# A change to a kernel

A Trainium2 kernel in raw Bass. Each change is traced through the code before it is run; then its result is given, and at the end why.

## The inputs

From the reference program:

~~~python
kernel_name = 'mk_flamingo_gated_d1_seqx_r4_ed6da2'
~~~

The reference program's inputs, by name, type and shape:

~~~text
x: float32 [8, 512, 512]
ctx_2048: float32 [8, 1601, 512]
g_xattn: float32 [1]
g_ffn: float32 [1]
L0_xattn_wq: float32 [512, 512]
L0_xattn_bq: float32 [512]
L0_xattn_wkv: float32 [1024, 512]
L0_xattn_bkv: float32 [1024]
L0_xattn_wp: float32 [512, 512]
L0_xattn_bp: float32 [512]
L0_ffn_gate_w: float32 [32, 512]
L0_ffn_gate_bias: float32 [32]
L0_ffn_w1: float32 [32, 512, 256]
L0_ffn_w2: float32 [32, 256, 512]
L0_ffn_w3: float32 [32, 512, 256]
L0_ffn_shared_gate: float32 [512, 512]
L0_ffn_shared_up: float32 [512, 512]
L0_ffn_shared_down: float32 [512, 512]
~~~

## The kernel

This version passes the check below. Parts that the changes do not touch are left out, as marked.

~~~python
from contextlib import ExitStack
import concourse.bass as bass
from concourse import mybir
FP32, FP16, BF16, I32, U32 = (mybir.dt.float32, mybir.dt.float16, mybir.dt.bfloat16,
                              mybir.dt.int32, mybir.dt.uint32)
ALU = mybir.AluOpType
ACT = mybir.ActivationFunctionType
X_AXIS = mybir.AxisListType.X
B, N, D = 8, 512, 512
M = 1601
HEADS, DH = 16, 32
P = 128
TT = N // P
DC = D // P
KT = (M + P - 1) // P
GROUPS, GH = 4, 4
PIECES = 4
PIECE = [M // PIECES + (1 if i < M % PIECES else 0) for i in range(PIECES)]
PIECE_AT = [sum(PIECE[:i]) for i in range(PIECES)]
E, TOPK, EGROUPS, EPG, CAP, F, FS = 32, 4, 4, 8, 128, 256, 512
TOK = B * N
FSC, FC = FS // P, F // P
KSPLIT = 3 * DH
SCALE = 1.0 / float(DH) ** 0.5
EPS = 1e-5
ROUND = 12582912.0
CT_SLOTS = 3
V_EARLY = min(6, (KT - 1) // 2)
SBANKS = 2
V_LATE = SBANKS
HEADS_AT = 2
POOL_STEPS = [[kt for kt in range(KT) if kt not in (4, 8, KT - 1)] for g in range(GROUPS - 1)] + [[1, 4, 7, 10]]
POOL_PER = sum(len(s) for s in POOL_STEPS)
NBANKS = 4
VAR_AT = 5
UN = 4
AHEAD = UN - 1
HALF = D // 2
DMA = 16
SETUP_SPARES = -(4 * DC + 2) % NBANKS
def rows(t):
    return min(P, M - t * P)
def prep_tiles(g, step=None):
    score_max = [("max", g, j, qt, i) for j in range(GH) for qt in range(TT) for i in range(PIECES)]
    at = [[] for _ in range(KT)]
    at[0] = [("q", g)] + [("k", g, i) for i in range(PIECES // 2)]
    at[1] = [("k", g, i) for i in range(PIECES // 2, PIECES)]
    first, last = 3, KT - 2
    per = -(-len(score_max) // (last - first))
    for s in range(first, last):
        at[s] = score_max[(s - first) * per:(s - first + 1) * per]
    at[last] = [("maxT", g)]
    return at[step] if step is not None else [t for s in at for t in s]
def adds_before(g, kt):
    return sum(len(s) for s in POOL_STEPS[:g]) + POOL_STEPS[g].index(kt)
def first_keys():
    return [key for key in prep_tiles(0) if key[0] == "k"]
def first_queries():
    left = [("v", t) for t in range(V_EARLY, KT - V_LATE)]
    return prep_tiles(0)[0:1] + left + [key for key in prep_tiles(0)[1:] if key[0] != "k"]
def values_after(t):
    return t // 2 - 1 if t % 2 == 0 and 0 <= t // 2 - 1 < V_EARLY else None
def setup_order():
    return ([("wqT", c) for c in range(DC)] + [("wpT", c) for c in range(DC)]
            + [("wkT", c) for c in range(DC)] + [("wvT", c) for c in range(DC)]
            + [("gateT",), ("swp",)] + [("spare", i) for i in range(SETUP_SPARES)])
def batch_order():
    order = []
    for t in range(KT):
        order.append(("ctxT", t))
        if values_after(t) is not None:
            order.append(("v", values_after(t)))
    order += first_keys()
# ... lines 74 to 87 left out
    order += [("down", t) for t in range(TT)]
    return order + [("spare", i) for i in range(-len(order) % NBANKS)]
def batch_spares():
    return sum(key[0] == "spare" for key in batch_order())
def expert_order():
    order = [("hgT", 0)]
    for u in range(UN):
        order += [("eg", u), ("eu", u)] + ([("hgT", u + 1)] if u + 1 < UN else []) + [("ey", u)]
    return order
class Ring:
    def __init__(self):
        self.n, self.base, self.per, at = {}, {}, {}, 0
        for stage, order, times in (("setup", setup_order(), 1), ("batch", batch_order(), B),
                                    ("expert", expert_order(), E // UN)):
            assert len(order) % NBANKS == 0 and len(set(order)) == len(order)
            for i, key in enumerate(order):
                self.n[(stage,) + key] = i
            self.base[stage], self.per[stage] = at // NBANKS, len(order) // NBANKS
            at += len(order) * times
    def bank(self, *key):
        return self.n[key] % NBANKS
    def done(self, it, *key):
        stage = key[0]
        k = self.base[stage] + self.n[key] // NBANKS + 1
        return k if stage == "setup" else it * self.per[stage] + k
class Steps:
    def __init__(self, engine, sem, wait_carrier=None):
        self.engine, self.sem, self.wait_carrier = engine, sem, wait_carrier
        self.base, self.k, self.it, self.per = 0, 0, None, 0
    def mark(self, instruction):
        self.k += 1
        instruction.then_inc(self.sem, 1)
    def value(self):
        return self.base + self.k if self.it is None else self.it * self.per + (self.base + self.k)
    def settle(self):
        self.engine.wait_ge(self.sem, self.value())
    def carry_wait(self):
        self.engine.sem_inc(self.wait_carrier, 1)
    def enter(self, it, per):
        self.base, self.k, self.it, self.per = self.base + self.k, 0, it, per
    def leave(self, times):
        assert self.k <= self.per, (self.k, self.per)
        self.settle()
        if self.k < self.per:
            self.engine.sem_inc(self.sem, self.per - self.k)
        self.base, self.k, self.it = self.base + self.per * times, 0, None
def build(nc, x, ctx_in, g_xattn, g_ffn, wq, bq, wkv, bkv, wp, bp, gate_w, gate_bias, w1, w2, w3,
          shared_gate, shared_up, shared_down, out):
    x_v = x.rearrange("b (t p) d -> b p t d", p=P)
    out_v = out[0:TOK, :].rearrange("(b t p) d -> b p t d", p=P, t=TT)
    h_scr = nc.dram_tensor("h_rows", [TOK + CAP, D], FP32).ap()
    h_v = h_scr[0:TOK, :].rearrange("(b t p) d -> b p t d", p=P, t=TT)
    slot_scr = nc.dram_tensor("slot_rows", [CAP * E, 2], FP32).ap()
    slot_v = slot_scr.rearrange("(c e) w -> c e w", e=E)
    w1_v = w1.rearrange("e (c p) f -> e p c f", p=P)
    w3_v = w3.rearrange("e (c p) f -> e p c f", p=P)
    w2_v = w2.rearrange("e (c p) d -> e p c d", p=P)
    max_scr = nc.dram_tensor("max_rows", [2, GH * TT, P], FP16).ap()
    ring = Ring()
    ctx = ExitStack()
    with ctx:
        def sb(name, shape, dt):
            return ctx.enter_context(nc.sbuf_tensor(name, shape, dt))
        def sem(name):
            return ctx.enter_context(nc.semaphore(name))
# ... lines 153 to 241 left out
        def part(buf, first, count, pattern, **sizes):
            return buf[:, first:first + count, :].rearrange(pattern, **sizes)
        w_len = DC * F
        homes = [c[:, 0:6 * w_len].bitcast(FP32) for c in (ctx_hi_flat, ctx_lo_flat)]
# ... lines 246 to 256 left out
        s_ps = [ctx.enter_context(nc.psum_tensor(f"s_ps{j}", [P, 512], FP32)) for j in range(SBANKS)]
        r_ps = [ctx.enter_context(nc.psum_tensor(f"r_ps{i}", [P, 512], FP32)) for i in range(NBANKS)]
        o_ps = ctx.enter_context(nc.psum_tensor("o_ps", [P, 512], FP32))
        sum_ps = ctx.enter_context(nc.psum_tensor("sum_ps", [P, 512], FP32))
# ... lines 261 to 323 left out
        def full(eng, it, *key):
            k = ring.bank(*key)
            eng.wait_ge(bank_full[k], ring.done(it, *key))
            return r_ps[k]
        def free_of(*key):
            return bank_free[ring.bank(*key)]
        @block.sync
        def _(sp):
# ... lines 332 to 338 left out
            for dst, src in ((bp_row, bp), (bv_row, bkv[D:2 * D]), (gbias, gate_bias)):
                sp.dma_start(dst[:, :], src.rearrange("(o n) -> o n", o=1).to_broadcast([P, src.shape[0]])
                             ).then_inc(small_in, DMA)
            for i, g_ in enumerate((g_xattn, g_ffn)):
                sp.dma_start(tanhs[:, i:i + 1], g_.rearrange("(o n) -> o n", o=1).to_broadcast([P, 1])
                             ).then_inc(small_in, DMA)
            sp.dma_start(gate_raw[:, :], gate_w).then_inc(small_in, DMA)
            sp.wait_ge(w_int_ready, 1)
            sp.dma_start(probs[:, 0], w_v["wk"]).then_inc(raw_w_in[0], DMA)
            sp.wait_ge(w_int_ready, 2)
            sp.dma_start(probs[:, 1], w_v["wv"]).then_inc(raw_w_in[1], DMA)
            sp.dma_start(su[:, :, :], shared_up.rearrange("(c p) n -> p c n", p=P)).then_inc(shared_in, DMA)
            sp.dma_start(sd[:, :, :], shared_down.rearrange("(c p) n -> p c n", p=P)).then_inc(shared_in, DMA)
            sp.wait_ge(consts_ready, 1)
            sp.dma_start(out[TOK:TOK + CAP, :], zero_rows[:, :]).then_inc(rows_init, DMA)
            sp.dma_start(h_scr[TOK:TOK + CAP, :], zero_rows[:, :]).then_inc(rows_init, DMA)
            sp.dma_start(slot_v, slot_init[:, :, :]).then_inc(rows_init, DMA)
            with sp.Fori(0, B) as b:
                for t in range(KT):
                    if t == CT_SLOTS:
                        sp.wait_ge(h_out, b * DMA + DMA)
                        sp.wait_ge(out_written, b * DMA + DMA)
                        sp.dma_start(xin[:, :, :], x_v[b]).then_inc(x_in, DMA)
                    if t >= CT_SLOTS:
                        key = ("batch", "ctxT", t - CT_SLOTS)
                        sp.wait_ge(bank_full[ring.bank(*key)], ring.done(b, *key))
                    sp.dma_start(ctx_raw[0:rows(t), t % CT_SLOTS, :],
                                 ctx_in.rearrange("b m d -> b m d")[b, t * P:t * P + rows(t), :]
                                 ).then_inc(ctx_raw_in[t % CT_SLOTS], DMA)
                def stack_queries(g, r):
                    sp.wait_ge(q_split, b * GROUPS + g + 1)
                    for j in range(GH):
                        src = slice(j * DH, (j + 1) * DH)
                        for k, part in enumerate((q_hi, q_hi, q_lo)):
                            sp.dma_start(q_stack[k * DH:(k + 1) * DH, r, j, :], part[src, :]).then_inc(stack_in, DMA)
                def stack_keys(g, r):
                    sp.wait_ge(k_split, b * GROUPS + g + 1)
                    for j in range(GH):
                        src = slice(j * DH, (j + 1) * DH)
                        for k, part in enumerate((k_hi, k_lo, k_hi)):
                            sp.dma_start(k_stack[k * DH:(k + 1) * DH, r, j, :], part[src, :]).then_inc(stack_in, DMA)
                for g in range(GROUPS):
                    r = g % 2
                    if g == 0:
                        stack_keys(g, r)
                        stack_queries(g, r)
                    else:
                        stack_queries(g, r)
                        stack_keys(g, r)
# ... lines 388 to 390 left out
                    sp.dma_start(q_stack[KSPLIT:KSPLIT + 1, r, :, :].rearrange("o j n -> o (j n)"),
                                 max_scr[r].rearrange("(o a) n -> o (a n)", o=1)).then_inc(max_in, DMA)
                sp.wait_ge(acc_summed, b * GROUPS + GROUPS)
                sp.dma_start(sg[:, :, :], shared_gate.rearrange("(c p) n -> p c n", p=P)).then_inc(sg_in, DMA)
                sp.wait_ge(h_ready, b + 1)
                sp.dma_start(h_v[b], work[:, :, :]).then_inc(h_out, DMA)
            sp.wait_ge(rows_init, 3 * DMA)
            def expert_weights_in(e, u):
                sp.dma_start(e_w1[u], w1_v[e]).then_inc(e_w_in[u], DMA)
                sp.dma_start(e_w3[u], w3_v[e]).then_inc(e_w_in[u], DMA)
                sp.dma_start(e_w2[u], w2_v[e]).then_inc(e_w_in[u], DMA)
            for u in range(UN):
                if u == UN - 1:
                    sp.wait_ge(route_ready, B)
                expert_weights_in(u, u)
            sp.wait_ge(slots_written, B * TT * TOPK * DMA)
            sp.dma_start(e_slots[:, :, :], slot_v).then_inc(e_slots_in, DMA)
            with sp.Fori(1, E // UN) as it:
                for u in range(UN):
                    key = ("expert", "ey", u)
                    sp.wait_ge(bank_full[ring.bank(*key)], it * ring.per["expert"] + ring.done(0, *key) - ring.per["expert"])
                    expert_weights_in(it * UN + u, u)
        @block.tensor
        def _(pe):
            def open_tile(it, *key):
                k = ring.bank(*key)
                pe.wait_ge(bank_free[k], ring.done(it, *key))
                return r_ps[k]
            def close(last, *key):
                last.then_inc(bank_full[ring.bank(*key)], 1)
            pe.wait_ge(consts_ready, 1)
            for w, name in enumerate(("wqT", "wpT")):
                pe.wait_ge(w_int_ready, w + 1)
                for c in range(DC):
                    ps = open_tile(0, "setup", name, c)[:, :].bitcast(BF16)
# ... lines 426 to 432 left out
                    for r in range(4):
                        last = nc.tensor.transpose(ps[:, r * P:(r + 1) * P], probs[:, w, r, c * P:(c + 1) * P], ident[:, :])
                    close(last, "setup", name, c)
            pe.wait_ge(small_in, 8 * DMA)
            ps = open_tile(0, "setup", "gateT")
            for c in range(DC):
                last = nc.tensor.transpose(ps[:, c * E:(c + 1) * E], gate_raw[:, c * P:(c + 1) * P], ident[0:E, 0:E])
            close(last, "setup", "gateT")
            ps = open_tile(0, "setup", "swp")
            for r in range(4):
                last = nc.tensor.matmul(ps[:, r * P:(r + 1) * P], swp[:, r:r + 1].to_broadcast([P, P]), ident[:, :],
                                        start=True, stop=True)
            close(last, "setup", "swp")
            for i in range(SETUP_SPARES):
                ps = open_tile(0, "setup", "spare", i)
                close(nc.tensor.matmul(ps[0:DH, 0:DH], ones[:, :], ones[:, :], start=True, stop=True), "setup", "spare", i)
            pe.wait_ge(shared_in, 2 * DMA)
            with pe.Fori(0, B) as b:
                def int_transposes(name):
                    for c in range(DC):
                        ps = open_tile(b, "batch", name, c)[:, :].bitcast(BF16)
                        for t in range(TT):
                            last = nc.tensor.transpose(ps[:, t * P:(t + 1) * P], q_int[:, t, c * P:(c + 1) * P], identb[:, :])
                        close(last, "batch", name, c)
                def values(t):
                    pe.wait_ge(ctx_lo_ready, b * KT + t + 1)
                    w = rows(t)
                    ps = open_tile(b, "batch", "v", t)
                    n = 0
                    for a, wt in ((ctx_hi, wkv_hi), (ctx_lo, wkv_hi), (ctx_hi, wkv_lo)):
                        for c in range(DC):
                            last = nc.tensor.matmul(ps[0:w, :], a[:, c, t * P:t * P + w], wt[:, 1, c, :],
                                                    start=(n == 0), stop=(n == 3 * DC - 1))
                            n += 1
                    close(last, "batch", "v", t)
                def late_value(i, n):
                    t = KT - V_LATE + i
                    a, wt = ((ctx_hi, wkv_hi), (ctx_lo, wkv_hi), (ctx_hi, wkv_lo))[n // DC]
                    w, c = rows(t), n % DC
                    last = nc.tensor.matmul(s_ps[i][0:w, :], a[:, c, t * P:t * P + w], wt[:, 1, c, :],
                                            start=(n == 0), stop=(n == 3 * DC - 1))
                    if n == 3 * DC - 1:
                        last.then_inc(late_v_ready, 1)
                def prep(key):
                    kind, g = key[0], key[1]
                    if kind == "v":
                        values(key[1])
                        return
                    r = g % 2
                    ps = open_tile(b, "batch", *key)
# ... lines 483 to 494 left out
                    elif kind == "max":
# ... lines 496 to 499 left out
                        last = nc.tensor.matmul(ps[:, 0:w], q_stack[0:KSPLIT, r, j, qt * P:(qt + 1) * P],
                                                k_stack[0:KSPLIT, r, j, at:at + w], start=True, stop=True)
                    else:
                        pe.wait_ge(row_max_ready, b * GROUPS + g + 1)
                        last = nc.tensor.transpose(ps[0:GH * TT, 0:P], row_max[:, :], ident[:, :])
                    close(last, "batch", *key)
                def scores_of(g, kt, j):
                    w = rows(kt)
                    if kt == 0 and j == 0:
                        pe.wait_ge(max_in, b * GROUPS * DMA + (g + 1) * DMA)
                    pe.wait_ge(probs_ready, b * GROUPS * KT * GH + (g * KT + kt) * GH + j + 1)
                    nc.tensor.matmul(s_ps[j % SBANKS][0:w, :], k_stack[:, g % 2, j, kt * P:kt * P + w],
                                     q_stack[:, g % 2, j, :], start=True, stop=True).then_inc(scores_ready, 1)
                def weighted(g, kt, is_v):
# ... lines 514 to 520 left out
                    half = (g * KT + kt) % 2
                    dst = o_ps if is_v else sum_ps
                    for j in range(GH):
                        h = g * GH + j
                        lhs = v_sb[0:w, kt, h * DH:(h + 1) * DH] if is_v else ones[0:w, :]
                        last = nc.tensor.matmul(dst[j * DH:(j + 1) * DH, :], lhs, probs[0:w, half, j, :],
                                                start=(kt == (0 if is_v else first_sums)), stop=(is_v and kt == KT - 1))
                    if is_v == (kt in POOL_STEPS[g]):
                        last.then_inc(probs_used, 1)
                def accumulated_sums(g):
                    pe.wait_ge(probs_added, b * POOL_PER * GH + (adds_before(g, POOL_STEPS[g][-1]) + 1) * GH)
                    for j in range(GH):
                        last = nc.tensor.matmul(sum_ps[j * DH:(j + 1) * DH, :], ones[:, :], prob_acc[:, j, :],
                                                start=False, stop=True)
                    last.then_inc(acc_summed, 1)
                def heads_out(g):
                    pe.wait_ge(heads_copied, b * GROUPS + g + 2)
                    pe.wait_ge(sums_copied, b * GROUPS + g + 2)
                    ps = open_tile(b, "batch", "oT", g)
                    for t in range(TT):
                        last = nc.tensor.transpose(ps[:, t * P:(t + 1) * P], oT_sb[:, t * P:(t + 1) * P], ident[:, :])
                    close(last, "batch", "oT", g)
                    ps = open_tile(b, "batch", "sumT", g)
                    for t in range(TT):
                        last = nc.tensor.matmul(ps[:, t * GH:(t + 1) * GH], sum_sb[:, t * P:(t + 1) * P],
                                                ident[:, ::DH], start=True, stop=True)
                    close(last, "batch", "sumT", g)
                for t in range(KT):
# ... lines 549 to 555 left out
                    close(last, "batch", "ctxT", t)
                    if values_after(t) is not None:
                        values(values_after(t))
                pe.wait_ge(ctx_lo_ready, b * KT + KT)
# ... lines 560 to 576 left out
                for g in range(GROUPS):
                    for kt in range(KT):
                        tiles = prep_tiles(g + 1, kt) if g + 1 < GROUPS else []
                        for j in range(GH):
                            if j == SBANKS and kt:
# ... lines 582 to 635 left out
                for t in range(TT):
                    for u in range(t + 1):
                        last = nc.tensor.matmul(ps[:, t * E:(t + 1) * E], tri[:, :] if u == t else onesb[:, :],
                                                chosen[:, u, :], start=(u == 0), stop=(u == t))
                close(last, "batch", "cum")
                ps = open_tile(b, "batch", "total")
                for t in range(TT):
                    last = nc.tensor.matmul(ps[:, 0:E], onesb[:, :], chosen[:, t, :], start=(t == 0), stop=(t == TT - 1))
                close(last, "batch", "total")
                pe.wait_ge(act_ready, b * FSC + FSC)
                for t in range(TT):
                    ps = open_tile(b, "batch", "down", t)
                    for f in range(FSC):
                        last = nc.tensor.matmul(ps[:, :], actT[:, f, t * P:(t + 1) * P], sd[:, f, :],
                                                start=(f == 0), stop=(f == FSC - 1))
                    close(last, "batch", "down", t)
                for i in range(batch_spares()):
                    ps = open_tile(b, "batch", "spare", i)
                    close(nc.tensor.matmul(ps[0:DH, 0:DH], ones[:, :], ones[:, :], start=True, stop=True), "batch", "spare", i)
            with pe.Fori(0, E // UN) as it:
                def rows_transposed(u):
                    pe.wait_ge(e_rows_in[u], it * DMA + DMA)
                    ps = open_tile(it, "expert", "hgT", u)
                    for c in range(DC):
                        last = nc.tensor.transpose(ps[:, c * P:(c + 1) * P], e_rows[u][:, c * P:(c + 1) * P], ident[:, :])
                    close(last, "expert", "hgT", u)
                rows_transposed(0)
                for u in range(UN):
                    pe.wait_ge(e_w_in[u], it * 3 * DMA + 3 * DMA)
                    pe.wait_ge(free_of("expert", "hgT", u), ring.done(it, "expert", "hgT", u) + 1)
                    for name, wt in (("eg", e_w1), ("eu", e_w3)):
                        ps = open_tile(it, "expert", name, u)
                        for f in range(FC):
                            for c in range(DC):
                                last = nc.tensor.matmul(ps[:, f * P:(f + 1) * P], wt[u][:, c, f * P:(f + 1) * P],
                                                        e_rowsT[:, u % 2, c, :], start=(c == 0), stop=(c == DC - 1))
                        close(last, "expert", name, u)
# ... lines 673 to 681 left out
        def _(act):
            step = Steps(act, act_step)
            act.wait_ge(small_in, 8 * DMA)
            nc.scalar.activation(tanhs[:, :], tanhs[:, :], ACT.Tanh).then_inc(tanh_ready, 1)
            for w, name in enumerate(("wqT", "wpT")):
                dst = (wqT, wpT)[w]
                for c in range(DC):
                    ps = full(act, 0, "setup", name, c)[:, :].bitcast(BF16)
                    nc.scalar.copy(dst[:, c, :], ps[:, 0:D]).then_inc(free_of("setup", name, c), 1)
            for w, name in enumerate(("wkT", "wvT")):
                for c in range(DC):
                    ps = full(act, 0, "setup", name, c)
                    nc.scalar.copy(wkv_hi[:, w, c, :], ps[:, :]).then_inc(hi_ready, 1)
            ps = full(act, 0, "setup", "gateT")
            nc.scalar.copy(gateT[:, :, :].rearrange("p c e -> p (c e)"), ps[:, 0:DC * E]).then_inc(free_of("setup", "gateT"), 1)
            act.sem_inc(probs_ready, SBANKS)
            act.sem_inc(heads_copied, 1)
            act.sem_inc(sums_copied, 1)
            hi_setup = 2 * DC
            hi_per = KT + GROUPS * PIECES
            with act.Fori(0, B) as b:
                step.enter(b, 8)
                def int_copies(name):
                    for c in range(DC):
                        ps = full(act, b, "batch", name, c)[:, :].bitcast(BF16)
                        nc.scalar.copy(qT_int[:, c, :], ps[:, 0:N]).then_inc(evac_act, 1)
                        act.wait_ge(evac_act, b * (2 * DC + 1) + (c + 1 if name == "xT" else DC + 1 + c + 1))
                        act.sem_inc(free_of("batch", name, c), 1)
                def prep(key):
                    kind, g = key[0], key[1]
                    if kind == "k":
                        at, w = PIECE_AT[key[2]], PIECE[key[2]]
                        if key[2] == 0 and (g > 0):
                            act.wait_ge(stack_in, b * GROUPS * 24 * DMA + g * 24 * DMA)
                        ps = full(act, b, "batch", *key)
                        nc.scalar.activation(k_hi[:, at:at + w], ps[:, 0:w], ACT.Identity,
                                             bias=bk_col[:, g:g + 1]).then_inc(hi_ready, 1)
                    elif kind == "maxT":
                        ps = full(act, b, "batch", *key)
                        nc.scalar.mul(max_row[:, :], ps[0:GH * TT, 0:P], -1.0).then_inc(max_row_ready, 1)
                        act.wait_ge(max_row_ready, b * GROUPS + g + 1)
                        act.sem_inc(free_of("batch", *key), 1)
                def exps(g, kt):
                    w = rows(kt)
                    half = (g * KT + kt) % 2
                    act.wait_ge(probs_used, b * GROUPS * KT + g * KT + kt + 1)
                    for j in range(GH):
                        act.wait_ge(scores_ready, b * GROUPS * KT * GH + (g * KT + kt) * GH + j + 1)
                        n = g * KT + kt - 2
                        if n >= 0 and n % KT in POOL_STEPS[n // KT]:
                            act.wait_ge(probs_added, b * POOL_PER * GH + adds_before(n // KT, n % KT) * GH + j + 1)
                        nc.scalar.activation(probs[0:w, half, j, :], s_ps[j % SBANKS][0:w, :], ACT.Exp).then_inc(probs_ready, 1)
                def copy_heads(g):
                    act.wait_ge(probs_used, b * GROUPS * KT + (g + 1) * KT + 2)
                    nc.scalar.copy(oT_sb[:, :], o_ps[:, :]).then_inc(heads_copied, 1)
                def copy_sums(g):
                    act.wait_ge(acc_summed, b * GROUPS + g + 1)
                    nc.scalar.copy(sum_sb[:, :], sum_ps[:, :]).then_inc(sums_copied, 1)
# ... lines 740 to 752 left out
                act.wait_ge(evac_act, b * (2 * DC + 1) + DC + 1)
                act.sem_inc(free_of("batch", "sx"), 1)
                for key in first_queries():
                    prep(key)
# ... lines 757 to 767 left out
                act.wait_ge(var_ready, b * 2 + 2)
                nc.scalar.activation(std[:, :], mv[:, :, 1], ACT.Sqrt, bias=eps[:, :]).then_inc(std_ready, 1)
                for c in range(DC):
                    ps = full(act, b, "batch", "hT", c)
                    nc.scalar.copy(hT[:, c, :], ps[:, :]).then_inc(free_of("batch", "hT", c), 1)
                ps = full(act, b, "batch", "logits")
                nc.scalar.activation(scores[:, :, :].rearrange("p t e -> p (t e)"), ps[:, 0:TT * E],
                                     ACT.Sigmoid).then_inc(scores_sig, 1)
                act.wait_ge(scores_sig, b + 1)
                act.sem_inc(free_of("batch", "logits"), 1)
                for f in range(FSC):
                    ps = full(act, b, "batch", "gate", f)
                    if f:
                        act.wait_ge(act_ready, b * FSC + f)
                    nc.scalar.activation(sig[:, :], ps[:, :], ACT.Sigmoid).then_inc(sig_ready, 1)
                act.wait_ge(out_ready, b + 1)
                nc.scalar.dma_start(out_v[b], xin[:, :, :]).then_inc(out_written, DMA)
                step.leave(B)
            with act.Fori(0, E // UN) as it:
                def copy_rows(u):
                    ps = full(act, it, "expert", "hgT", u)
                    nc.scalar.copy(e_rowsT[:, u % 2, :, :].rearrange("p c n -> p (c n)"), ps[:, :]
                                   ).then_inc(free_of("expert", "hgT", u), 1)
                copy_rows(0)
                for u in range(UN):
                    ps = full(act, it, "expert", "eg", u)
                    nc.scalar.activation(e_sig[:, :], ps[:, 0:FC * P], ACT.Sigmoid).then_inc(e_sig_ready, 1)
                    if u + 1 < UN:
                        copy_rows(u + 1)
        @block.vector
        def _(dve):
            step = Steps(dve, dve_step, dve_wait_carrier)
            V = nc.vector
            def row_scales(src, scale_out):
                step.mark(V.tensor_reduce(out=amax[:, :], in_=src[:, :, :], op=ALU.max, axis=X_AXIS, apply_absolute_value=True))
                step.settle()
                step.mark(V.tensor_scalar(scale_out[:, :], amax[:, :], 1.0 / 127.0, 1e-8, ALU.mult, ALU.max))
                step.settle()
                step.mark(V.reciprocal(inv[:, :], scale_out[:, :]))
                step.settle()
            def quantise_rows(src, tiles):
                for t in tiles:
                    step.mark(V.tensor_scalar(src[:, t, :], src[:, t, :], inv[:, t:t + 1], 127.0, ALU.mult, ALU.min))
                step.settle()
                for t in tiles:
                    step.mark(V.tensor_scalar(src[:, t, :], src[:, t, :], -127.0, ROUND, ALU.max, ALU.add))
                step.settle()
                for t in tiles:
                    last = V.tensor_scalar(q_int[:, t, :], src[:, t, :], ROUND, None, ALU.subtract)
                    if t < TT - 1:
                        step.mark(last)
                return last
            def quantise(src, scale_out):
                row_scales(src, scale_out)
                return quantise_rows(src, range(TT))
            for k in range(NBANKS):
                dve.sem_inc(bank_free[k], 1)
            dve.sem_inc(probs_used, 2)
            dve.sem_inc(h_out, DMA)
            dve.sem_inc(out_written, DMA)
            step.mark(V.memset(carry[:, :], 0.0))
            step.mark(V.memset(gsum[:, :, :], -3.0e38))
# ... lines 830 to 835 left out
                quantise(probs[:, w], scale).then_inc(w_int_ready, 1)
            for w, name in enumerate(("wkT", "wvT")):
                for c in range(DC):
                    ps = full(dve, 0, "setup", name, c)
                    dve.wait_ge(hi_ready, w * DC + c + 1)
                    V.tensor_tensor(wkv_lo[:, w, c, :], ps[:, :], wkv_hi[:, w, c, :], ALU.subtract
                                    ).then_inc(free_of("setup", name, c), 1)
            dve.wait_ge(tanh_ready, 1)
            dve.wait_ge(rows_init, 3 * DMA)
            ps = full(dve, 0, "setup", "swp")
            V.tensor_scalar(swp_row[:, :], ps[:, :], tanhs[:, 0:1], None, ALU.mult).then_inc(free_of("setup", "swp"), 1)
            for i in range(SETUP_SPARES):
                full(dve, 0, "setup", "spare", i)
                dve.sem_inc(free_of("setup", "spare", i), 1)
            step.mark(V.tensor_scalar(bq_col[:, :], bq_col[:, :], SCALE, None, ALU.mult))
            V.tensor_scalar(bp_row[:, :], bp_row[:, :], tanhs[:, 0:1], None, ALU.mult).then_inc(row_consts_ready, 1)
            hi_setup, hi_per = 2 * DC, KT + GROUPS * PIECES
            with dve.Fori(0, B) as b:
                step.enter(b, 400)
                def variances():
                    for t in range(TT):
                        step.mark(V.bn_stats(stats[:, t, :], xin[:, t, :]))
                    step.settle()
                    step.carry_wait()
                    for t in range(TT):
                        last = V.bn_aggr(mv[:, t, :], stats[:, t, :])
                        if t < TT - 1:
                            step.mark(last)
                    last.then_inc(var_ready, 1)
                def inverse_std(n):
                    dve.wait_ge(std_ready, b * 2 + n)
                    step.mark(V.reciprocal(rstd[:, :], std[:, :]))
                    step.settle()
                def normalised(t):
                    return V.tensor_scalar(work[:, t, :], xin[:, t, :], mv[:, t, 0:1], rstd[:, t:t + 1],
                                           ALU.subtract, ALU.mult)
                def x_part(t):
# ... lines 873 to 890 left out
                def prep(key):
                    kind, g = key[0], key[1]
                    if kind == "v":
                        value_tile(key[1])
                        return
                    if kind == "q":
                        if g:
# ... lines 898 to 907 left out
                    elif kind == "k":
# ... lines 909 to 915 left out
                        if i == PIECES - 1:
                            dve.wait_ge(free_of("batch", *key), ring.done(b, "batch", *key) + 1)
                            dve.sem_inc(k_split, 1)
                    elif kind == "max":
                        j, qt, i = key[2:]
# ... lines 921 to 941 left out
                def value_tile(t):
                    w = rows(t)
                    ps = full(dve, b, "batch", "v", t)
                    V.tensor_tensor(v_sb[0:w, t, :], ps[0:w, :], bv_row[0:w, :], ALU.add).then_inc(free_of("batch", "v", t), 1)
                for t in range(KT):
# ... lines 947 to 952 left out
                    dve.wait_ge(ctx_lo_ready, b * KT + t + 1)
                    dve.sem_inc(free_of("batch", "ctxT", t), 1)
                    if values_after(t) is not None:
                        value_tile(values_after(t))
                    x_part(t)
# ... lines 958 to 1034 left out
                def expert_masks():
# ... lines 1036 to 1040 left out
                    step.settle()
                    with nc.allow_low_precision("counts of 0 and 1") if hasattr(nc, "allow_low_precision") else ExitStack():
                        V.tensor_reduce(out=chosen[:, :, :], in_=onehot[:, :, :, :].rearrange("p t k e -> p t e k"),
                                        op=ALU.add, axis=X_AXIS).then_inc(chosen_ready, 1)
# ... lines 1045 to 1048 left out
                def expert_weights():
# ... lines 1050 to 1052 left out
                    step.settle()
                    step.mark(V.tensor_scalar(wsum[:, :], wsum[:, :], 1e-20, None, ALU.add))
                    step.settle()
                    step.mark(V.reciprocal(wrec[:, :], wsum[:, :]))
# ... lines 1057 to 1061 left out
                def swiglu(f):
                    dve.wait_ge(sig_ready, b * FSC + f + 1)
                    pg = r_ps[ring.bank("batch", "gate", f)]
                    V.tensor_tensor(gsil[:, :], pg[:, :], sig[:, :], ALU.mult).then_inc(free_of("batch", "gate", f), 1)
                    dve.wait_ge(free_of("batch", "gate", f), ring.done(b, "batch", "gate", f) + 1)
                    pu = full(dve, b, "batch", "up", f)
                    V.tensor_tensor(actT[:, f, :], pu[:, :], gsil[:, :], ALU.mult).then_inc(act_ready, 1)
                    dve.wait_ge(act_ready, b * FSC + f + 1)
                    dve.sem_inc(free_of("batch", "up", f), 1)
                for f, part in enumerate((scores_in_groups, best_groups_and_experts, expert_masks, expert_weights)):
                    swiglu(f)
# ... lines 1073 to 1079 left out
                def add_shared(t):
                    ps = full(dve, b, "batch", "down", t)
                    V.scalar_tensor_tensor(out=xin[:, t, :], in0=ps[:, :], scalar=tanhs[:, 1:2], in1=xin[:, t, :],
                                           op0=ALU.mult, op1=ALU.add).then_inc(free_of("batch", "down", t), 1)
# ... lines 1084 to 1086 left out
                step.settle()
                add_shared(0)
                step.mark(V.tensor_reduce(out=pos[:, :, :], in_=picked[:, :, :, :], op=ALU.add, axis=X_AXIS))
                step.settle()
                add_shared(1)
                step.mark(V.tensor_scalar(over[:, :, :], pos[:, :, :], float(CAP), float(2 * E * CAP), ALU.is_ge, ALU.mult))
                step.mark(V.scalar_tensor_tensor(out=slotf[:, :, :], in0=pos[:, :, :], scalar=float(E), in1=eidxf[:, :, :],
                                                 op0=ALU.mult, op1=ALU.add))
                step.settle()
                V.tensor_tensor(slot[:, :, :], slotf[:, :, :], over[:, :, :], ALU.add).then_inc(route_ready, 1)
                for t in range(2, TT):
                    add_shared(t)
                dve.wait_ge(free_of("batch", "down", TT - 1), ring.done(b, "batch", "down", TT - 1) + 1)
                dve.sem_inc(out_ready, 1)
                for i in range(batch_spares()):
                    full(dve, b, "batch", "spare", i)
                    dve.sem_inc(free_of("batch", "spare", i), 1)
                step.leave(B)
            def weight_of(it, u):
                return e_slots[:, it * UN + u, 1:2]
            for it in range(E // UN):
                for u in range(UN):
                    dve.wait_ge(e_sig_ready, it * UN + u + 1)
                    pg = r_ps[ring.bank("expert", "eg", u)]
                    key = ("expert", "eg", u)
                    V.tensor_tensor(e_gsil[:, :], pg[:, 0:FC * P], e_sig[:, :], ALU.mult).then_inc(free_of(*key), 1)
                    dve.wait_ge(free_of(*key), ring.done(it, *key) + 1)
                    pu = full(dve, it, "expert", "eu", u)
                    V.tensor_tensor(e_act[:, u % 2, :, :].rearrange("p f n -> p (f n)"), pu[:, 0:FC * P], e_gsil[:, :], ALU.mult
                                    ).then_inc(e_act_ready, 1)
                    dve.wait_ge(e_act_ready, it * UN + u + 1)
                    dve.sem_inc(free_of("expert", "eu", u), 1)
                    dve.wait_ge(e_slots_in, DMA)
                    e = it * UN + u
                    if e >= 2:
# ... lines 1122 to 1126 left out
                    dve.wait_ge(e_y_ready, it * UN + u + 1)
                    dve.sem_inc(free_of("expert", "ey", u), 1)
        @block.gpsimd
        def _(pool):
            step = Steps(pool, pool_step, pool_wait_carrier)
            G = nc.gpsimd
            for m in (ident, identb):
                step.mark(G.memset(m[:, :], 0.0))
            for m, v in ((onesb, 1.0), (ones, 1.0), (tri, 1.0), (eps, EPS), (zero_rows, 0.0), (slot_init, 0.0)):
                ap = m[:, :, :] if m is slot_init else m[:, :]
                step.mark(G.memset(ap, v))
            step.mark(G.iota(lane[:, :], [[1, E]], base=0, channel_multiplier=0, allow_small_or_imprecise_dtypes=True))
            step.settle()
            for m in (ident, identb):
                step.mark(G.affine_select(out=m[:, :], in_=m[:, :], compare_op=ALU.not_equal, fill=1.0, base=0,
                                          pattern=[[-1, P]], channel_multiplier=1))
            step.mark(G.affine_select(out=tri[:, :], in_=tri[:, :], compare_op=ALU.is_gt, fill=0.0, base=0,
                                      pattern=[[1, P]], channel_multiplier=-1))
            step.mark(G.iota(slot_init[:, :, 0].bitcast(I32), [[0, E]], base=TOK, channel_multiplier=1))
            step.settle()
            pool.sem_inc(consts_ready, 1)
            pool.sem_inc(payload_free, 1)
            step.mark(G.iota(token[:, :, :], [[P, TT], [0, TOPK]], base=0, channel_multiplier=1,
                             allow_small_or_imprecise_dtypes=True))
            pool.wait_ge(row_consts_ready, 1)
            pool.wait_ge(rows_init, 3 * DMA)
            with pool.Fori(0, B) as b:
                step.enter(b, 8)
                pool.wait_ge(q_int_ready, b * 2 + 1)
                for t in range(TT):
                    last = G.tensor_tensor(xin[:, t, :], xin[:, t, :], bp_row[:, :], ALU.add)
                    if t < TT - 1:
                        step.mark(last)
                last.then_inc(x_biased, 1)
                for g in range(GROUPS):
                    for kt in POOL_STEPS[g]:
                        half, n = (g * KT + kt) % 2, adds_before(g, kt)
                        first = kt == POOL_STEPS[g][0]
                        if first:
                            pool.wait_ge(acc_summed, b * GROUPS + g)
                        for j in range(GH):
                            pool.wait_ge(probs_ready, b * GROUPS * KT * GH + (g * KT + kt) * GH + SBANKS + j + 1)
                            if first:
                                step.carry_wait()
                                last = G.tensor_copy(prob_acc[:, j, :], probs[:, half, j, :])
                            else:
                                pool.wait_ge(probs_added, b * POOL_PER * GH + (n - 1) * GH + j + 1)
                                last = G.tensor_tensor(prob_acc[:, j, :], prob_acc[:, j, :], probs[:, half, j, :],
                                                       ALU.add)
                            last.then_inc(probs_added, 1)
                pool.wait_ge(payload_free, b + 1)
                step.settle()
                step.carry_wait()
                step.mark(G.tensor_copy(payload_i[:, :, :, 0], token[:, :, :]))
                step.settle()
                step.carry_wait()
                step.mark(G.tensor_scalar(token[:, :, :], token[:, :, :], float(N), None, ALU.add))
                pool.wait_ge(route_ready, b + 1)
                step.carry_wait()
                for t in range(TT):
                    for k in range(TOPK):
                        G.indirect_dma_start(out=slot_scr, out_offset=bass.IndirectOffsetOnAxis(ap=slot[:, t, k:k + 1], axis=0),
                                             in_=payload[:, t, k, :], in_offset=None, bounds_check=E * CAP - 1,
                                             oob_is_err=False).then_inc(slots_written, DMA)
                pool.wait_ge(slots_written, b * TT * TOPK * DMA + TT * TOPK * DMA)
                pool.sem_inc(payload_free, 1)
                step.leave(B)
            pool.wait_ge(h_out, B * DMA + DMA)
            pool.wait_ge(out_written, B * DMA + DMA)
            pool.wait_ge(e_slots_in, DMA)
            def gather(it, u):
                key = ("expert", "hgT", u)
                pool.wait_ge(bank_full[ring.bank(*key)], it * ring.per["expert"] + ring.done(0, *key) - ring.per["expert"])
                step.carry_wait()
                G.indirect_dma_start(out=e_rows[u][:, :], out_offset=None, in_=h_scr,
                                     in_offset=bass.IndirectOffsetOnAxis(ap=e_slots[:, it * UN + u, 0:1].bitcast(I32), axis=0),
                                     bounds_check=TOK + CAP - 1, oob_is_err=True).then_inc(e_rows_in[u], DMA)
            def add_rows(it, u):
                pool.wait_ge(e_y_ready, it * UN + u + 1)
                for h in range(2):
                    if it * UN + u:
                        pool.wait_ge(rows_added[h], (it * UN + u) * DMA)
                    step.carry_wait()
                    G.indirect_dma_start(out=out,
                                         out_offset=bass.IndirectOffsetOnAxis(ap=e_slots[:, it * UN + u, 0:1].bitcast(I32), axis=0),
                                         in_=e_y[u % 2][:, h * HALF:(h + 1) * HALF], in_offset=None, element_offset=h * HALF,
                                         bounds_check=TOK + CAP - 1, oob_is_err=True,
                                         compute_op=ALU.add).then_inc(rows_added[h], DMA)
# ... lines 1215 to 1220 left out
            for h in range(2):
                pool.wait_ge(rows_added[h], E * DMA)
_INS = ["x", "ctx_2048", "g_xattn", "g_ffn", "L0_xattn_wq", "L0_xattn_bq", "L0_xattn_wkv", "L0_xattn_bkv",
        "L0_xattn_wp", "L0_xattn_bp", "L0_ffn_gate_w", "L0_ffn_gate_bias", "L0_ffn_w1", "L0_ffn_w2", "L0_ffn_w3",
        "L0_ffn_shared_gate", "L0_ffn_shared_up", "L0_ffn_shared_down"]
def kernel(**inputs):
    import numpy as np
    import concourse.bacc as bacc
    from concourse.bass_utils import run_bass_kernel_spmd
    nc = bacc.Bacc("TRN2", target_bir_lowering=False, num_devices=1)
    arrays, args = {}, []
    for name in _INS:
        a = np.ascontiguousarray(inputs[name])
        arrays[f"in_{name}"] = a
        args.append(nc.dram_tensor(f"in_{name}", a.shape, mybir.dt.from_np(a.dtype), kind="ExternalInput").ap())
    out = nc.dram_tensor("out_rows", (TOK + CAP, D), FP32, kind="ExternalOutput").ap()
# ... lines 1237 to 1241 left out
    r = run_bass_kernel_spmd(nc, [arrays], core_ids=[0])
    return r.results[0]["out_rows"][0:TOK].reshape(B, N, D)
~~~

## The check

Each version is built for the chip and then run in the instruction-level simulator with its race detector on. The run must end, and the outputs must be finite and agree with the reference within bounds. A version can fail by a data race, a semaphore race, a deadlock, NaN or inf, wrong values, a read of memory that it has not written, or a refusal by the build. The simulator fills memory that was never written with NaN and refuses most reads of bytes that still belong to an earlier tile. The race detector takes semaphore waits and drains, with what follows from them, as order. Queue order serves between TensorE's matmuls and transposes, except in the row-tile case below; on another engine it does not order a compute instruction's write after an earlier compute instruction's read, whatever the distance. It also counts as data races, when nothing orders them, two engines on one PSUM bank and 32-partition quadrant, reads included; two matmuls from different row tiles of one tiling mode into one bank and quadrant; and two Pool instructions in which different Q7 cores both read or both write the same 16 partitions, the cores being counted from each operand's start partition. A wait on an engine's compute instruction covers its earlier compute instructions. Most reads of SBUF or PSUM bytes last written under another tensor's name are refused, padding included.

## Change 1, to the kernel above

~~~diff
--- before.py
+++ after.py
@@ -353,7 +353,7 @@
             sp.dma_start(out[TOK:TOK + CAP, :], zero_rows[:, :]).then_inc(rows_init, DMA)
             sp.dma_start(h_scr[TOK:TOK + CAP, :], zero_rows[:, :]).then_inc(rows_init, DMA)
             sp.dma_start(slot_v, slot_init[:, :, :]).then_inc(rows_init, DMA)
-            with sp.Fori(0, B) as b:
+            for b in range(0, B):
                 for t in range(KT):
                     if t == CT_SLOTS:
                         sp.wait_ge(h_out, b * DMA + DMA)
@@ -405,7 +405,7 @@
                 expert_weights_in(u, u)
             sp.wait_ge(slots_written, B * TT * TOPK * DMA)
             sp.dma_start(e_slots[:, :, :], slot_v).then_inc(e_slots_in, DMA)
-            with sp.Fori(1, E // UN) as it:
+            for it in range(1, E // UN):
                 for u in range(UN):
                     key = ("expert", "ey", u)
                     sp.wait_ge(bank_full[ring.bank(*key)], it * ring.per["expert"] + ring.done(0, *key) - ring.per["expert"])
@@ -447,7 +447,7 @@
                 ps = open_tile(0, "setup", "spare", i)
                 close(nc.tensor.matmul(ps[0:DH, 0:DH], ones[:, :], ones[:, :], start=True, stop=True), "setup", "spare", i)
             pe.wait_ge(shared_in, 2 * DMA)
-            with pe.Fori(0, B) as b:
+            for b in range(0, B):
                 def int_transposes(name):
                     for c in range(DC):
                         ps = open_tile(b, "batch", name, c)[:, :].bitcast(BF16)
@@ -652,7 +652,7 @@
                 for i in range(batch_spares()):
                     ps = open_tile(b, "batch", "spare", i)
                     close(nc.tensor.matmul(ps[0:DH, 0:DH], ones[:, :], ones[:, :], start=True, stop=True), "batch", "spare", i)
-            with pe.Fori(0, E // UN) as it:
+            for it in range(0, E // UN):
                 def rows_transposed(u):
                     pe.wait_ge(e_rows_in[u], it * DMA + DMA)
                     ps = open_tile(it, "expert", "hgT", u)
@@ -699,7 +699,7 @@
             act.sem_inc(sums_copied, 1)
             hi_setup = 2 * DC
             hi_per = KT + GROUPS * PIECES
-            with act.Fori(0, B) as b:
+            for b in range(0, B):
                 step.enter(b, 8)
                 def int_copies(name):
                     for c in range(DC):
@@ -783,7 +783,7 @@
                 act.wait_ge(out_ready, b + 1)
                 nc.scalar.dma_start(out_v[b], xin[:, :, :]).then_inc(out_written, DMA)
                 step.leave(B)
-            with act.Fori(0, E // UN) as it:
+            for it in range(0, E // UN):
                 def copy_rows(u):
                     ps = full(act, it, "expert", "hgT", u)
                     nc.scalar.copy(e_rowsT[:, u % 2, :, :].rearrange("p c n -> p (c n)"), ps[:, :]
@@ -850,7 +850,7 @@
             step.mark(V.tensor_scalar(bq_col[:, :], bq_col[:, :], SCALE, None, ALU.mult))
             V.tensor_scalar(bp_row[:, :], bp_row[:, :], tanhs[:, 0:1], None, ALU.mult).then_inc(row_consts_ready, 1)
             hi_setup, hi_per = 2 * DC, KT + GROUPS * PIECES
-            with dve.Fori(0, B) as b:
+            for b in range(0, B):
                 step.enter(b, 400)
                 def variances():
                     for t in range(TT):
@@ -1150,7 +1150,7 @@
                              allow_small_or_imprecise_dtypes=True))
             pool.wait_ge(row_consts_ready, 1)
             pool.wait_ge(rows_init, 3 * DMA)
-            with pool.Fori(0, B) as b:
+            for b in range(0, B):
                 step.enter(b, 8)
                 pool.wait_ge(q_int_ready, b * 2 + 1)
                 for t in range(TT):
~~~

### Trace

1. The diff, in order.
- Hunk 1, SP batch loop: `sp.Fori(0, B)` becomes `for b in range(0, B)`. It touches `x_in`, `ctx_raw_in`, `stack_in`, `max_in`, `sg_in`, `h_out`, with indices `x_v[b]`, `h_v[b]`, `ctx_in[b, ...]`.
- Hunk 2, SP expert loop: `it` runs 1 to 7, touching `e_w_in[u]` and weight indices `it * UN + u`.
- Hunk 3, PE batch loop: banks `r_ps`, `s_ps`, `o_ps`, `sum_ps`; waits on `bank_free`, `probs_ready` and others.
- Hunk 4, PE expert loop: `e_rows_in`, `e_w_in`, ring banks.
- Hunk 5, ACT batch loop: contains `step.enter(b, 8)` and `step.leave(B)` on `act_step`.
- Hunk 6, ACT expert loop: ring banks, `e_sig_ready`.
- Hunk 7, DVE batch loop: contains `step.enter(b, 400)` and `step.leave(B)` on `dve_step`.
- Hunk 8, Pool batch loop: contains `step.enter(b, 8)` and `step.leave(B)` on `pool_step`.

2. SP batch loop. The question is whether any Python state in the body assumed a single trace. The printed waits are pure functions of `b`: `sp.wait_ge(h_out, b * DMA + DMA)` gives 16 at b=0, 80 at b=4, 128 at b=7. DVE presets `h_out` by 16, and each pass adds 16 through `sp.dma_start(h_v[b], ...)`, so the thresholds match one increment per earlier pass. `ring.done(b, *key)` returns `it * self.per[stage] + k` and alters nothing in `ring`. The helpers `stack_queries` and `stack_keys` are redefined per pass and called within the same pass, so they see the right `b`. Lines 388 to 390 are left out. Nothing printed here changes value.

3. SP expert loop. The wait is `it * per + ring.done(0, key) - per`. At it=1 that is `done(0, key)`, at it=7 it is `6 * per + done(0, key)`, the completion of the previous trip. Weight index is 4 at it=1, u=0 and 31 at it=7, u=3, inside E = 32. It closes on arithmetic alone.

4. PE loops. Does a PE counter accumulate in Python? `open_tile` waits `ring.done(it, *key)`, and `close` increments the bank semaphore once. Within one traversal each key closes once, and the unrolled loop issues B traversals, as the runtime loop executed. `scores_of` waits for `b * GROUPS * KT * GH + (g * KT + kt) * GH + j + 1`: with KT = 13, 1 at the start, 209 for b=1, and 1664 for the last. The preset `act.sem_inc(probs_ready, SBANKS)` lies outside the loop and is still issued once. The expert loop has the form `it * DMA + DMA`, 16 through 128. No `Steps` object appears on PE. Several PE lines are left out; the printed ones close.

5. The `Steps` class, used by ACT, DVE and Pool, does carry Python state. `enter` does:
`self.base, self.k, self.it, self.per = self.base + self.k, 0, it, per`
`leave(times)` settles, adds `self.per - self.k` to the semaphore, then does:
`self.base, self.k, self.it = self.base + self.per * times, 0, None`
The factor `times` is B = 8. With a body traced once, it moves `base` past all eight runtime passes. Does it still agree when the body is traced eight times?

6. DVE by hand. Let S be the count on entry at b=0.
- b=0: base = S, k = 0, it = 0. `value()` is `0 * 400 + S + k`. Each mark increments `dve_step` by 1, so every settle is reachable. `leave` waits S + k and raises the semaphore to S + 400. Python then sets base = S + 400 * 8 = S + 3200.
- b=1: `enter` sets base = S + 3200, it = 1, k = 0. After k marks `value()` is `400 + S + 3200 + k` = S + 3600 + k. The semaphore really holds S + 400 + k.
- The shortfall is 3200. At b=4 the traced thresholds would be S + 4 * 3200 + 1600 + k = S + 14400 + k against a true S + 1600 + k, and at b=7 S + 25200 + k against S + 2800 + k.

7. Could another source supply the missing 3200 at b=1? `dve_step` is handed to `Steps(dve, dve_step, dve_wait_carrier)`. `mark` adds 1 and `leave` adds `per - k`, the latter after its own `settle`. Increments beyond the blocked settle sit behind it in DVE's own instruction stream, so they cannot arrive. Another engine adding thousands to `dve_step` appears in no printed line, and the b=0 arithmetic shows the intended count is complete without one.

8. Does DVE definitely meet a settle in pass b=1? `variances()` contains `step.settle()`, `inverse_std` contains one, and `leave` always runs one. Parts of `x_part` and `expert_masks` are left out, but the routing code after `swiglu` has printed settles too. So DVE stops for ever somewhere in pass 1, no later than `step.leave(B)`.

9. ACT by hand, entry count A. Pass 0 ends at A + 8 and base = A + 64. In pass 1 the `leave` settle waits for `8 + A + 64 + k` = A + 72 + k; the semaphore holds A + 8 + k. It is short by 64, so ACT would hang even with DVE healthy. The assertion `self.k <= self.per` depends on `k` reset to 0 by each `enter`, so it does not fire at build.

10. Pool by hand, entry count G. Three marked adds of `xin` precede `step.settle()` after `pool.wait_ge(payload_free, b + 1)`. At b=0 that settle waits G + 3, which is met. At b=1 it waits 8 + G + 64 + 3 = G + 75 against G + 11 held. This is a third independent stall.

11. Could a race or wrong data be met before the stall? In pass 0 all thresholds equal the old ones. In pass 1 the cross-engine waits are unchanged, and the `Steps` waits are only larger, hence stricter. A stricter wait removes no order. No operand or buffer is new, so a placement or operand refusal has nothing to rest on. The largest threshold, near S + 25600 on `dve_step`, is a plain immediate, and the passing kernel already waits on `stack_in` in the order of 8 * 4 * 24 * 16 = 12288.

12. ACT expert loop: `ring.done(it, ...)` is again pure in `it`. It is never reached, since ACT stalls in its batch loop.

13. Weighing. Hunks 1 to 4 and 6 keep their values. Hunks 5, 7 and 8 make `leave(B)` advance `base` by eight passes after each single pass. The stall in pass 1 is certain on every schedule, and a race or wrong value needs some weakened wait, of which none was found. The forecast is a hang in the second batch, with DVE, ACT and Pool each waiting on their own step semaphore for a value nobody can supply.

Verdict before the run: it deadlocks (chance of passing: 2 in 100).

### Result

The version deadlocked.

~~~text
DeadlockException: Deadlock detected!
simulate(): machine quiescent with 29 timeline(s) still parked — deadlock:
  core 0 I-19681: parked on SemWait { wait: SyncWait { sync_type: semaphore, id: 127, ant_name: Some("var_ready"), wait_mode: sem_ge_imm, wait_value: Some(3), wait_reg: None }, receive_overhead_ns: 8 }
  core 0 I-245: parked on SemWait { wait: SyncWait { sync_type: semaphore, id: 111, ant_name: Some("bank_full3"), wait_mode: sem_ge_imm, wait_value: Some(94), wait_reg: None }, receive_overhead_ns: 0 }
  core 0 I-26214: parked on SemWait { wait: SyncWait { sync_type: semaphore, id: 116, ant_name: Some("dve_step"), wait_mode: sem_ge_imm, wait_value: Some(3636), wait_reg: None }, receive_overhead_ns: 11 }
[cut]
~~~

## Trying a fix

Step 6 found this: `dve_step` waits for 3636, which is S + 3600 + k with S + k = 36, where 436 is right. Changing only `leave`, to `leave(1)`, would still count `b` twice. Each unrolled pass needs `enter(0, ...)` and `leave(1)`, also on ACT and Pool (steps 9, 10).

~~~diff
--- before.py
+++ after.py
@@ -701,5 +701,5 @@
             hi_per = KT + GROUPS * PIECES
             for b in range(0, B):
-                step.enter(b, 8)
+                step.enter(0, 8)
                 def int_copies(name):
                     for c in range(DC):
@@ -783,5 +783,5 @@
                 act.wait_ge(out_ready, b + 1)
                 nc.scalar.dma_start(out_v[b], xin[:, :, :]).then_inc(out_written, DMA)
-                step.leave(B)
+                step.leave(1)
             for it in range(0, E // UN):
                 def copy_rows(u):
@@ -852,5 +852,5 @@
             hi_setup, hi_per = 2 * DC, KT + GROUPS * PIECES
             for b in range(0, B):
-                step.enter(b, 400)
+                step.enter(0, 400)
                 def variances():
                     for t in range(TT):
@@ -1102,5 +1102,5 @@
                     full(dve, b, "batch", "spare", i)
                     dve.sem_inc(free_of("batch", "spare", i), 1)
-                step.leave(B)
+                step.leave(1)
             def weight_of(it, u):
                 return e_slots[:, it * UN + u, 1:2]
@@ -1152,5 +1152,5 @@
             pool.wait_ge(rows_init, 3 * DMA)
             for b in range(0, B):
-                step.enter(b, 8)
+                step.enter(0, 8)
                 pool.wait_ge(q_int_ready, b * 2 + 1)
                 for t in range(TT):
@@ -1191,5 +1191,5 @@
                 pool.wait_ge(slots_written, b * TT * TOPK * DMA + TT * TOPK * DMA)
                 pool.sem_inc(payload_free, 1)
-                step.leave(B)
+                step.leave(1)
             pool.wait_ge(h_out, B * DMA + DMA)
             pool.wait_ge(out_written, B * DMA + DMA)
~~~

Pass b now starts from base S + 400 * b on DVE and from its entry count + 8 * b on ACT and Pool, so every `value()` equals the count that the runtime loop reached, and the final bases agree too. All other waits keep their values. The remaining risk is a second fault behind the stall, such as order that the runtime loop's branch supplied or a left-out line that needs a runtime index; the build having succeeded speaks against the latter. Chance of passing: 90 in 100.

The patched version passed the check.

The run confirms the arithmetic for all three `Steps` objects together, though no pair of hunks was tested alone; the patched version was not run on a chip. It cures the fault: each threshold is back at the count that can be reached, with no order added. It gives up no part of the change. The pair `enter(0, ...)` and `leave(1)` is not the only cure, though the text before the run says that each pass needs it: `enter(b, ...)` could stay if `leave` moved `base` only after the last pass. The padding increments in `leave` stay, now needed only because `leave(1)` still advances `base` by `per`. No other printed place needs mending.

## Why change 1 failed

The deciding rule comes from the code: a threshold must not exceed the count that the semaphore can reach without an increment that itself depends on this wait having passed. In the original kernel, `Fori` traced `enter` and `leave` once, and `b * per` gave the runtime offset, so advancing by all eight passes was right. A chip would hang too; the Trainium skill's page "Debugging Trainium Hangs" lists unsatisfiable semaphore waits as a usual cause.

The trace in hindsight. The forecast of a deadlock in the second batch was right, and steps 6 and 7 decided it. Step 13 goes too far in "DVE, ACT and Pool each waiting on their own step semaphore": the printed waits include `var_ready` for 3, which is likely ACT, before its `leave`. Pool must first pass `q_int_ready` at 3, whose increment is left out, so its place is unsettled. The ACT and Pool arithmetic of steps 9 and 10 (short by 64 each) is right, but the message does not show that either was reached; the patched version has neither fault.

To carry over. When a runtime loop is unrolled in Python, check every helper that keeps trace-time counters: a method that advances its base by all trips is right only if it is traced once, so recompute its second-trip threshold against the increments actually issued.
